# A change to a kernel

A Trainium2 kernel in Tile. Each change is traced through the code before it is run; then its result is given, and at the end why.

## The inputs

From the reference program:

~~~python
kernel_name = 'mk_pixart_resid_d1_seqx_r4_b2ca75'
~~~

The reference program's inputs, by name, type and shape:

~~~text
x: float32 [2, 1024, 256]
cond_1024: float32 [2, 256]
ctx_1024: float32 [2, 77, 256]
L0_xcond_attn1_wq: float32 [256, 1024]
L0_xcond_attn1_wk: float32 [256, 1024]
L0_xcond_attn1_wv: float32 [256, 1024]
L0_xcond_attn1_wo: float32 [1024, 256]
L0_xcond_attn1_bo: float32 [256]
L0_xcond_attn2_wq: float32 [256, 1024]
L0_xcond_attn2_wk: float32 [256, 1024]
L0_xcond_attn2_wv: float32 [256, 1024]
L0_xcond_attn2_wo: float32 [1024, 256]
L0_xcond_attn2_bo: float32 [256]
L0_xcond_ff_w1: float32 [256, 2048]
L0_xcond_ff_b1: float32 [2048]
L0_xcond_ff_w2: float32 [1024, 256]
L0_xcond_ff_b2: float32 [256]
L0_xcond_norm1_w: float32 [256, 512]
L0_xcond_norm1_b: float32 [512]
L0_xcond_norm2_w: float32 [256, 512]
L0_xcond_norm2_b: float32 [512]
L0_xcond_norm3_w: float32 [256, 512]
L0_xcond_norm3_b: float32 [512]
L0_ffn_w1: float32 [1024, 256]
L0_ffn_b1: float32 [1024]
L0_ffn_w2: float32 [256, 1024]
L0_ffn_b2: float32 [256]
~~~

## The kernel

This version passes the check below. Parts that the changes do not touch are left out, as marked.

~~~python
from contextlib import ExitStack
import concourse.bass as bass
import concourse.tile as tile
from concourse import mybir
from concourse.masks import make_identity
from concourse._compat import with_exitstack
FP = mybir.dt.float32
BF = mybir.dt.bfloat16
I32 = mybir.dt.int32
AF = mybir.ActivationFunctionType
ALU = mybir.AluOpType
AX = mybir.AxisListType
ET = mybir.EngineType
P = 128
B, S, D = 2, 1024, 256
CTX = 77
H, DH = 16, 64
NP = H // 2
INNER = H * DH
DFF = 4 * D
F = 1024
NT = B * S // P
TB = S // P
DC = D // P
EPS = 1e-5
QSCALE = 1.0 / DH ** 0.5
MAGIC = 12582912.0
@with_exitstack
def block_kernel(ctx: ExitStack, tc: tile.TileContext, a: dict, out: bass.AP):
    nc = tc.nc
    PSUM = bass.MemoryType.PSUM
    def g(name):
        return a["L0_" + name]
    ps2 = ctx.enter_context(tc.tile_pool(name="ps2", bufs=2, space=PSUM))
    def two_banks(name):
        return ps2.tile([P, 1024], FP, tag="s", name=name)
    const = ctx.enter_context(tc.tile_pool(name="const", bufs=1))
    small = ctx.enter_context(tc.tile_pool(name="small", bufs=2))
    hpool = ctx.enter_context(tc.tile_pool(name="hT", bufs=2))
    w8 = ctx.enter_context(tc.tile_pool(name="w8", bufs=2))
    dram = ctx.enter_context(
        tc.tile_pool(name="dram", bufs=1, space=bass.MemoryType.DRAM)
    )
    r_sb = const.tile([P, NT, D], FP, name="r_sb")
    xv = a["x"].rearrange("b (t p) d -> p (b t) d", p=P)
    ident = const.tile([P, P], FP, name="ident")
    make_identity(nc, ident)
    ident_bf = const.tile([P, P], BF, name="ident_bf")
    nc.vector.tensor_copy(ident_bf, ident)
    ones = const.tile([P, P], FP, name="ones")
    nc.gpsimd.memset(ones, 1.0)
    NV = 32
    vecT = const.tile([P, NV], FP, name="vecT")
    scsh = const.tile([P, 3, 2, DC, B], FP, name="scsh")
    def load_row(name, n, pool=const):
        t = pool.tile([P, n], FP, name="row_" + name)
        nc.sync.dma_start(out=t, in_=g(name).partition_broadcast(P))
        return t
    def newton_rsqrt(dst, x, n):
        t = small.tile([P, n], FP, tag=f"nr{n}", name="nr")
        nc.vector.tensor_scalar(
            dst.bitcast(I32), x.bitcast(I32), -0.5, float(0x5F3759DF), ALU.mult, ALU.add
        )
        for _ in range(3):
            nc.vector.tensor_tensor(t, dst, dst, ALU.mult)
            nc.vector.scalar_tensor_tensor(t, t, -0.5, x, ALU.mult, ALU.mult)
            nc.vector.scalar_tensor_tensor(dst, t, 1.5, dst, ALU.add, ALU.mult)
    def normed(dst, src, mv, rstd, i):
        nc.vector.tensor_scalar(
            dst, src, mv[:, i, 0:1], rstd[:, i : i + 1], ALU.subtract, ALU.mult
        )
    class Norm:
        def __init__(self, n, b, xnp):
            self.n, self.b, self.xnp = n, b, xnp
            self.mv = small.tile([P, TB, 2], FP, tag="mv8", name="mv")
            self.r = small.tile([P, TB], FP, tag="r8", name="r8")
            self.nm = small.tile([P, TB], FP, tag="nm8", name="nm8")
            self.xn = {}
        def stats(self, t):
            st = small.tile([P, 6], FP, tag="st6", name="st")
            nc.vector.bn_stats(st, r_sb[:, self.b * TB + t, :])
            nc.vector.bn_aggr(self.mv[:, t, :], st)
        def root(self):
            w = small.tile([P, TB], FP, tag="w8", name="w8")
            nc.vector.tensor_scalar_add(w, self.mv[:, :, 1], EPS)
            newton_rsqrt(self.r, w, TB)
            nc.vector.scalar_tensor_tensor(
                self.nm, self.mv[:, :, 0], -1.0, self.r, ALU.mult, ALU.mult
            )
        def centred(self, t):
            half = t // 4
            if t % 4 == 0:
                self.xn[half] = self.xnp.tile([P, 4, D], FP, tag="xn", name="xn")
            nc.scalar.activation(
                self.xn[half][:, t % 4, :], r_sb[:, self.b * TB + t, :], AF.Identity,
                bias=self.nm[:, t : t + 1], scale=self.r[:, t : t + 1],
            )
        def turned(self, half, c, bank):
            if half == 0 and c == 0:
                self.hT = hpool.tile([P, DC, S], FP, tag="hT", name=f"h{self.n}T_{self.b}")
            for i in range(4):
                nc.tensor.transpose(
                    bank[:, i * P : (i + 1) * P],
                    self.xn[half][:, i, c * P : (c + 1) * P],
                    ident,
                )
            nc.scalar.activation(
                self.hT[:, c, half * 512 : (half + 1) * 512],
                bank,
                AF.Identity,
                bias=scsh[:, self.n, 1, c, self.b : self.b + 1],
                scale=scsh[:, self.n, 0, c, self.b : self.b + 1],
            )
    def add_row(t, n, row):
        v = r_sb[:, t : t + n, :]
        nc.gpsimd.tensor_tensor(v, v, row.unsqueeze(1).to_broadcast([P, n, D]), ALU.add)
    NU = B * NP * 2
    SLOTS = TB // 2
    LAG = 6
    gu_stack = ExitStack()
    gu = gu_stack.enter_context(tc.tile_pool(name="gu", bufs=2))
    with ExitStack() as sa:
        p1 = sa.enter_context(tc.tile_pool(name="self1", bufs=1))
        p2 = sa.enter_context(tc.tile_pool(name="self2", bufs=2))
        p3 = sa.enter_context(tc.tile_pool(name="self3", bufs=14))
        xnp = sa.enter_context(tc.tile_pool(name="xn1", bufs=2))
        psx = sa.enter_context(tc.tile_pool(name="psx", bufs=1, space=PSUM))
# ... lines 128 to 133 left out
        def load_pair(n):
            at = n % NP * P
            for held, w in ((wks, "wk"), (wqs, "wq")):
                held[n] = p2.tile([P, DC, P], FP, tag=w, name=w)
                nc.sync.dma_start(
                    out=held[n],
                    in_=g("xcond_attn1_" + w).rearrange("(c p) n -> p c n", p=P)[
                        :, :, at : at + P
                    ],
                )
        def load_wv(n):
            at = n % (NP // 2) * 256
            wvs[n] = p2.tile([P, DC, 256], FP, tag="wv", name="wv")
            nc.sync.dma_start(
                out=wvs[n],
                in_=g("xcond_attn1_wv").rearrange("(c p) n -> p c n", p=P)[:, :, at : at + 256],
            )
        def load_wo(n):
            at = n % (NP // 2) * 2
            wos[n] = p2.tile([P, 2, D], FP, tag="wo", name="wo")
            nc.sync.dma_start(
                out=wos[n],
                in_=g("xcond_attn1_wo").rearrange("(c p) n -> p c n", p=P)[:, at : at + 2, :],
            )
        vec = p1.tile([NV, P], FP, name="vec")
        nw0 = p2.tile([P, DC, 2 * D], FP, tag="pacc", name="nw0")
        nw12 = w8.tile([P, 2, DC, 2 * D], FP, tag="aT", name="nw12")
        nw = [nw0, nw12[:, 0, :, :], nw12[:, 1, :, :]]
        ctx_sb = w8.tile([CTX, B, D], FP, tag="aT", name="ctx_sb")
# ... lines 163 to 175 left out
        def load_x(t, n):
            nc.sync.dma_start(out=r_sb[:, t : t + n, :], in_=xv[:, t : t + n, :])
        def load_nw(n):
            nc.sync.dma_start(
                out=nw[n], in_=g(f"xcond_norm{n + 1}_w").rearrange("(c p) f -> p c f", p=P)
            )
# ... lines 182 to 194 left out
        bo2 = load_row("xcond_attn2_bo", D)
        ffb2 = load_row("xcond_ff_b2", D)
        nc.sync.dma_start(out=ctx_sb, in_=a["ctx_1024"].rearrange("b k d -> k b d"))
        def piece_bank(name):
            return psx.tile([P, 512], FP, tag="f", name=name)
        def project(b, pair, which, half):
            held, w = (qTs, wqs) if which == "q" else (kTs, wks)
            at = (b, pair)
            w = w[b * NP + pair]
            if half == 0:
                pool = w8 if which == "q" else p2
                held[at] = pool.tile([P, S], FP, tag=which + "T", name=which + "T")
            pp = piece_bank("pp")
            for c in range(DC):
                nc.tensor.matmul(
# ... lines 210 to 216 left out
            if which == "q":
                nc.scalar.mul(o, pp, QSCALE)
            else:
                nc.scalar.copy(o, pp)
        def values(b, grp, t):
            if t == 0:
                vs[b, grp] = w8.tile([P, TB, 2 * P], FP, tag="v", name="v")
            pp = piece_bank("pv1")
            for i in range(2):
                for c in range(DC):
                    nc.tensor.matmul(
                        pp[:, i * 256 : (i + 1) * 256],
                        lhsT=h1T[b][:, c, (t + i) * P : (t + i + 1) * P],
                        rhs=wvs[b * NP // 2 + grp][:, c, :],
                        start=(c == 0),
                        stop=(c == DC - 1),
                    )
            nc.scalar.copy(
                vs[b, grp][:, t : t + 2, :], pp.rearrange("p (t d) -> p t d", d=256)
            )
        def back_to_tokens(b, grp, t):
            aT = aTs[b, grp]
            po = piece_bank("po")
            for i in range(2):
                for pp in range(2):
                    nc.tensor.matmul(
                        po[:, i * D : (i + 1) * D],
                        lhsT=aT[:, pp, (t + i) * P : (t + i + 1) * P],
                        rhs=wos[b * NP // 2 + grp][:, pp, :],
                        start=(pp == 0),
                        stop=(pp == 1),
                    )
            rv = r_sb[:, b * TB + t : b * TB + t + 2, :]
            nc.vector.tensor_tensor(rv, po.rearrange("p (t d) -> p t d", d=D), rv, ALU.add)
        def place(u):
            return u // (2 * NP), u // 2 % NP, u % 2
        def scores(u, kb):
            b, pair, qh = place(u)
            sc = two_banks("sc")
            for j in range(2):
                rows = slice(j * DH, (j + 1) * DH)
                nc.tensor.matmul(
                    sc[:, j * 512 : (j + 1) * 512],
                    lhsT=kTs[b, pair][rows, kb * P : (kb + 1) * P],
                    rhs=qTs[b, pair][rows, qh * 512 : (qh + 1) * 512],
# ... lines 262 to 264 left out
            sT[u, kb] = p3.tile([P, 1024], FP, tag="sT", name="sT")
            return sc
        def running_max(u, kb, sc):
            if kb == 1:
                maccs[u] = p2.tile([P, 1024], FP, tag="macc", name="macc")
            if kb:
                old = sT[u, 0] if kb == 1 else maccs[u]
                nc.vector.tensor_tensor(maccs[u], old, sc, ALU.max)
        def max_transposed(u):
            mt = two_banks("mt")
            for i in range(8):
                at = slice(i * P, (i + 1) * P)
                nc.tensor.transpose(mt[:, at], maccs[u][:, at], ident)
            mcols[u] = small.tile([P, 8], FP, tag="mcol", name="mcol")
            nc.vector.tensor_reduce(
                mcols[u], mt.rearrange("q (n k) -> q n k", k=P), AX.X, ALU.max
            )
            del maccs[u]
        def max_everywhere(u):
            mbs[u] = psx.tile([P, 1024], FP, tag="mb", name="mb")
            for i in range(8):
                nc.tensor.transpose(
                    mbs[u][:, i * P : (i + 1) * P],
                    mcols[u][:, i : i + 1].to_broadcast([P, P]),
                    ident,
                )
        def shifted(u, kb):
            nc.vector.tensor_tensor(sT[u, kb], sT[u, kb], mbs[u], ALU.subtract)
        def exponential(u, kb):
            t = sT[u, kb]
            nc.scalar.activation(t, t, AF.Exp)
            if u == NU - 1:
                return
            if kb == 1:
                paccs[u] = p2.tile([P, 1024], FP, tag="pacc", name="pacc")
            if kb:
                old = sT[u, 0] if kb == 1 else paccs[u]
                nc.gpsimd.tensor_tensor(paccs[u], old, t, ALU.add)
        def times_v(u, kb):
            b, pair, qh = place(u)
            if kb == 0:
                pavs[u] = psx.tile([P, 512], FP, tag="av", name="pav")
            for j in range(2):
# ... lines 308 to 314 left out
                )
            del sT[u, kb]
        def home(u):
            b, pair, qh = place(u)
            return aTs[b, pair // 2][:, pair % 2, qh * 512 : (qh + 1) * 512]
        def evacuated(u):
            b, pair, qh = place(u)
            if pair % 2 == 0 and qh == 0:
                aTs[b, pair // 2] = w8.tile([P, 2, S], FP, tag="aT", name="aT")
            nc.scalar.copy(home(u), pavs.pop(u))
        def sums_by_ones(tot, src, start, stop):
            for j in range(2):
                nc.tensor.matmul(
                    tot[j * DH : (j + 1) * DH, :512],
                    lhsT=ones[:, :DH],
                    rhs=src[:, j * 512 : (j + 1) * 512],
                    start=start,
                    stop=stop,
                )
        def summed(u):
            if u in paccs:
                tots[u] = two_banks("tot")
                sums_by_ones(tots[u], paccs.pop(u), True, True)
            rinvs[u] = p1.tile([P, 512], FP, tag="rinv", name="rinv")
            nc.scalar.copy(rinvs[u], tots.pop(u)[:, :512])
        def inverted(u, part):
            at = slice(part * P, (part + 1) * P)
            nc.vector.reciprocal(rinvs[u][:, at], rinvs[u][:, at])
        def normalised(u):
            nc.gpsimd.tensor_tensor(home(u), home(u), rinvs.pop(u), ALU.mult)
        h1T, mvs, rws, xns, pts = {}, {}, {}, {}, {}
        def first_stats(b, half):
            st = small.tile([P, 4, 6], FP, tag="st4", name="st")
            mv = mvs[b, half] = p1.tile([P, 4, 2], FP, tag="mv4", name="mv", bufs=4)
            rw = rws[b, half] = p1.tile([P, 3, 4], FP, tag="rw4", name="rw", bufs=4)
            for i in range(4):
                nc.vector.bn_stats(st[:, i, :], r_sb[:, b * TB + 4 * half + i, :])
                nc.vector.bn_aggr(mv[:, i, :], st[:, i, :])
            nc.vector.tensor_scalar(rw[:, 0, :], mv[:, :, 1], 1.0 + EPS, EPS * EPS, ALU.mult, ALU.add)
            nc.vector.tensor_scalar_add(rw[:, 1, :], mv[:, :, 1], EPS)
        def first_root(b, half):
            mv, rw = mvs[b, half], rws[b, half]
            nc.scalar.sqrt(rw[:, :2, :], rw[:, :2, :])
            nc.vector.reciprocal(rw[:, :2, :], rw[:, :2, :])
            nc.vector.scalar_tensor_tensor(
                rw[:, 2, :], mv[:, :, 0], -1.0, rw[:, 0, :], ALU.mult, ALU.mult
            )
        def first_xn(b, half, on_act):
            xn = xns[b, half] = xnp.tile([P, 4, D], FP, tag="xn", name="xn")
            mv, rw = mvs[b, half], rws[b, half]
            for i in range(4):
                src = r_sb[:, b * TB + 4 * half + i, :]
                if on_act:
                    nc.scalar.activation(
                        xn[:, i, :], src, AF.Identity,
                        bias=rw[:, 2, i : i + 1], scale=rw[:, 0, i : i + 1],
                    )
                else:
                    normed(xn[:, i, :], src, mv, rw[:, 0, :], i)
        def first_turned(b, half):
            if b not in h1T:
                h1T[b] = hpool.tile([P, DC, S], FP, tag="hT", name=f"h1T_{b}")
            pt = pts[b, half] = two_banks("pt_ln")
            for c in range(DC):
                for i in range(4):
                    at = c * 512 + i * P
                    nc.tensor.transpose(
                        pt[:, at : at + P], xns[b, half][:, i, c * P : (c + 1) * P], ident
                    )
        def first_T(b, half):
            pt = pts.pop((b, half))
            for c in range(DC):
                nc.scalar.activation(
                    h1T[b][:, c, half * 512 : (half + 1) * 512],
                    pt[:, c * 512 : (c + 1) * 512],
                    AF.Identity,
                    bias=scsh[:, 0, 1, c, b : b + 1],
                    scale=scsh[:, 0, 0, c, b : b + 1],
                )
        def first_y(b, half):
            for i in range(4):
                v = r_sb[:, b * TB + 4 * half + i, :]
                nc.gpsimd.tensor_scalar(
                    v, v, mvs[b, half][:, i, 0:1], rws[b, half][:, 1, i : i + 1],
                    ALU.subtract, ALU.mult,
                )
        def shift_scale(n):
            pe = piece_bank("pe")
            for oc in range(4):
                for c in range(DC):
# ... lines 405 to 418 left out
        HK = H * CTX
        HALF = HK // 2
        REST = HALF - 4 * P
        KB = B * CTX
        GU = 10 * D
        gd = [dram.tile([P, DC, HK], FP, name=f"gd{b}") for b in range(B)]
        ud = [dram.tile([HK, D], FP, name=f"ud{b}") for b in range(B)]
        cT = const.tile([P, DC, B, CTX], FP, name="cT")
        cross_home = [gu.tile([P, GU], FP, tag="gu", name=f"cw{i}") for i in range(2)]
        class CrossPair:
            def __init__(self, pair):
                self.pair = pair
                home, at = cross_home[pair % 2], 0
                def part(n):
                    nonlocal at
                    at += n
                    return home[:, at - n : at]
                self.w = {k: part(DC * P) for k in ("wk", "wv", "wq")}
                self.wo = part(D)
                self.kv, self.wqT = part(2 * KB), part(D)
                self.g, self.u = part(DC * KB), part(B * D)
                assert at <= GU
            def load(self):
                at = self.pair * P
                for k, t in self.w.items():
                    nc.sync.dma_start(
                        out=t.rearrange("p (c n) -> p c n", c=DC),
                        in_=g("xcond_attn2_" + k).rearrange("(c p) n -> p c n", p=P)[
                            :, :, at : at + P
                        ],
                    )
                nc.sync.dma_start(out=self.wo, in_=g("xcond_attn2_wo")[at : at + P, :])
            def keys_values(self):
                pk = piece_bank("pk2")
                for i, k in enumerate(("wk", "wv")):
                    for c in range(DC):
                        nc.tensor.matmul(
                            pk[:, i * KB : (i + 1) * KB],
                            lhsT=self.w[k][:, c * P : (c + 1) * P],
                            rhs=cT[:, c, :, :].rearrange("p b k -> p (b k)"),
                            start=(c == 0),
                            stop=(c == DC - 1),
                        )
                nc.scalar.copy(self.kv, pk[:, : 2 * KB])
            def queries_turned(self):
                pt = piece_bank("pt_wq")
                for c in range(DC):
                    at = slice(c * P, (c + 1) * P)
                    nc.tensor.transpose(pt[:, at], self.w["wq"][:, at], ident)
                nc.scalar.mul(self.wqT, pt[:, :D], QSCALE)
            def g_head(self, j):
                rows = slice(j * DH, (j + 1) * DH)
                pg = piece_bank("pg")
                for c in range(DC):
                    nc.tensor.matmul(
# ... lines 474 to 479 left out
                nc.scalar.copy(self.g, pg[:, : DC * KB])
                at = (2 * self.pair + j) * CTX
                gv = self.g.rearrange("p (c b k) -> p c b k", c=DC, b=B)
                for b in range(B):
                    nc.sync.dma_start(out=gd[b][:, :, at : at + CTX], in_=gv[:, :, b, :])
            def u_head(self, j):
                rows = slice(j * DH, (j + 1) * DH)
                pu = piece_bank("pu2")
                for b in range(B):
                    nc.tensor.matmul(
                        pu[:CTX, b * D : (b + 1) * D],
                        lhsT=self.kv[rows, KB + b * CTX : KB + (b + 1) * CTX],
                        rhs=self.wo[rows, :],
                        start=True,
                        stop=True,
                    )
                nc.scalar.copy(self.u[:CTX, :], pu[:CTX, :])
                at = (2 * self.pair + j) * CTX
                for b in range(B):
                    nc.sync.dma_start(
                        out=ud[b][at : at + CTX, :], in_=self.u[:CTX, b * D : (b + 1) * D]
                    )
        def context_turned():
            for b in range(B):
                pt = piece_bank("pt_c")
                for c in range(DC):
                    nc.tensor.transpose(
                        pt[:, c * P : c * P + CTX],
                        ctx_sb[:, b, c * P : (c + 1) * P],
                        ident[:CTX, :CTX],
                    )
                nc.vector.tensor_copy(
                    cT[:, :, b, :], pt[:, : DC * P].rearrange("p (c k) -> p c k", k=P)[:, :, :CTX]
                )
        Gs, Us = {}, {}
        def load_g(b):
            Gs[b] = gu.tile([P, GU], FP, tag="gu", name="G")[:, : DC * HK].rearrange(
                "p (c k) -> p c k", c=DC
            )
            nc.sync.dma_start(out=Gs[b], in_=gd[b])
        def load_u(b):
            Us[b] = gu.tile([P, GU], FP, tag="gu", name="U").rearrange("p (c d) -> p c d", d=D)
            for half in range(2):
                at = half * HALF
                nc.sync.dma_start(
                    out=Us[b][:, half * 5 : half * 5 + 4, :],
                    in_=ud[b][at : at + 512, :].rearrange("(c p) d -> p c d", p=P),
                )
                nc.sync.dma_start(
                    out=Us[b][:REST, half * 5 + 4, :], in_=ud[b][at + 512 : at + HALF, :]
                )
        norms, prs2 = {}, {}
        HB = 4
        def cross_scores(n, half):
            b, qb = n // TB, n % TB
            hT = norms[1, b].hT
            sc = two_banks("sc2")
            for i in range(2):
                at = (half * 2 + i) * HB * CTX
                for c in range(DC):
                    nc.tensor.matmul(
                        sc[:, i * 512 : i * 512 + HB * CTX],
                        lhsT=hT[:, c, qb * P : (qb + 1) * P],
                        rhs=Gs[b][:, c, at : at + HB * CTX],
                        start=(c == 0),
                        stop=(c == DC - 1),
                    )
            sv = sc.rearrange("p (i x) -> p i x", i=2)[:, :, : HB * CTX].rearrange(
                "p i (h k) -> p i h k", k=CTX
            )
            m = small.tile([P, 2, HB], FP, tag="m8", name="m8")
            nc.vector.tensor_reduce(m, sv, AX.X, ALU.max)
            prs2[n, half] = p3.tile([P, 1024], FP, tag="sT", name="pr2")
            ph = prs2[n, half][:, :HALF].rearrange("p (h k) -> p h k", k=CTX)
            nc.vector.tensor_tensor(
                ph.rearrange("p (i h) k -> p i h k", i=2),
                sv,
                m.unsqueeze(3).to_broadcast([P, 2, HB, CTX]),
                ALU.subtract,
            )
            nc.scalar.activation(ph, ph, AF.Exp)
            tot = small.tile([P, 2 * HB], FP, tag="t8", name="t8")
            nc.vector.tensor_reduce(tot, ph, AX.X, ALU.add)
            nc.vector.reciprocal(tot, tot)
            nc.gpsimd.tensor_tensor(
                ph, ph, tot.unsqueeze(2).to_broadcast([P, 2 * HB, CTX]), ALU.mult
            )
        pT2s = {}
        def cross_turned(n, part):
            pt = psx.tile([P, 1024], FP, tag="mb", name="pt_a") if part == 0 else piece_bank("pt_b")
            i, w = 0, REST if part else P
            for half in range(2):
                for c in ([4] if part else range(4)):
                    nc.tensor.transpose(
                        pt[:w, i * P : (i + 1) * P],
                        prs2[n, half][:, c * P : c * P + w],
                        ident,
                    )
                    i += 1
            t = pT2s[n, part] = p3.tile([P, 1024], FP, tag="sT", name="pT2")
            if part == 0:
                nc.scalar.copy(t[:, :512], pt[:, :512])
                nc.vector.tensor_copy(t[:, 512:], pt[:, 512:])
            else:
                nc.scalar.copy(t[:w, : 2 * P], pt[:w, : 2 * P])
                del prs2[n, 0], prs2[n, 1]
        def cross_out(n):
            b = n // TB
            po = psx.tile([P, 512], FP, tag="av", name="po2")
            for half in range(2):
                for c in range(5):
                    part, i, w = (1, half, REST) if c == 4 else (0, half * 4 + c, P)
                    nc.tensor.matmul(
                        po[:, :D],
                        lhsT=pT2s[n, part][:w, i * P : (i + 1) * P],
                        rhs=Us[b][:w, half * 5 + c, :],
                        start=(half + c == 0),
                        stop=(half == 1 and c == 4),
                    )
            rv = r_sb[:, n, :]
            nc.vector.tensor_tensor(rv, po[:, :D], rv, ALU.add)
            del pT2s[n, 0], pT2s[n, 1]
        def norm_piece(n, b, half, c):
            norms[n, b].turned(half, c, piece_bank("pt_n"))
        def norm_begin(n, b):
            norms[n, b] = Norm(n, b, xnp)
        pieces, inner, extras = {}, {}, {}
        def at_slot(held, slot, *job):
            held.setdefault(slot, []).append(job)
        NG = B * NP // 2
        NS = NU * SLOTS
        for n in range(NG):
            b, grp = n // (NP // 2), n % (NP // 2)
            at = 4 * SLOTS * n
            for k in range(4):
                which, half = "kq"[k // 2], k % 2
                pieces[at + k if n else at + 4 + k] = (project, b, 2 * grp + 1, which, half)
                pieces[at + (25 if n < NG - 1 else 23) + k] = (back_to_tokens, b, grp, 2 * k)
                if n:
                    pieces[at + ((-9, -8, -3, -2) if n > 1 else (-8, -7, -3, -2))[k]] = (
                        project, b, 2 * grp, which, half
                    )
                pieces[at + (-1, 4, 5, 6)[k] if n else at + k] = (values, b, grp, 2 * k)
            if n + 1 < NG:
                at_slot(extras, at + 1, load_pair, 2 * n + 2)
# ... lines 625 to 630 left out
        extras[2] += [(first_y, 1, 0), (first_turned, 1, 0), (first_T, 1, 0), (first_root, 1, 1),
                      (first_xn, 1, 1, True)]
        extras[3] = [(first_y, 1, 1), (first_turned, 1, 1), (first_T, 1, 1), (add_row, TB, TB, bo1)]
        extras[4] = [(shift_scale, 1)]
        extras[5] = [(shift_scale, 2)]
        extras[6] = [(context_turned,)]
        crosses = [CrossPair(pair) for pair in range(NP)]
        slots = iter(range(9, NS, 2))
        for pair, x in enumerate(crosses):
            at_slot(extras, max(7, 12 * pair - 4), x.load)
            for job in ((x.keys_values,), (x.queries_turned,), (x.g_head, 0), (x.u_head, 0),
                        (x.g_head, 1), (x.u_head, 1)):
                at_slot(inner, next(slots), *job)
        first = 78
        at_slot(extras, first - 1, norm_begin, 1, 0)
        for t in range(TB):
            at_slot(extras, first + t, lambda t=t: norms[1, 0].stats(t))
            at_slot(extras, first + 9 + t, lambda t=t: norms[1, 0].centred(t))
            if t % 2:
                at_slot(extras, first + 18 + t, add_row, t - 1, 2, bo2)
        at_slot(extras, first + 8, lambda: norms[1, 0].root())
        for k in range(4):
            at_slot(inner, first + 18 + 2 * k, norm_piece, 1, 0, k // 2, k % 2)
        at_slot(extras, 112, load_g, 0)
        at_slot(extras, 112, load_u, 0)
        for slot, n, half in ((NS, 0, 0), (NS, 0, 1), (NS + 1, 1, 0), (NS + 2, 1, 1),
                              (NS + 3, 2, 0), (NS + 4, 2, 1)):
            at_slot(inner, slot, cross_scores, n, half)
        for n in range(2):
            for job in ((cross_turned, n, 0), (cross_turned, n, 1), (cross_out, n)):
                at_slot(inner, NS + 6 + n, *job)
        pv = psx.tile([P, 512], FP, tag="f", name="pv")
        nc.tensor.transpose(pv[:, :NV], vec, ident[:NV, :NV])
        nc.vector.tensor_copy(vecT, pv[:, :NV])
        first_stats(0, 0)
        first_root(0, 0)
        first_xn(0, 0, True)
        first_y(0, 0)
        shift_scale(0)
        first_turned(0, 0)
        first_T(0, 0)
        first_stats(0, 1)
        first_root(0, 1)
        first_xn(0, 1, False)
        first_y(0, 1)
        project(0, 0, "k", 0)
        first_turned(0, 1)
        project(0, 0, "q", 0)
        first_T(0, 1)
        add_row(0, TB, bo1)
        for slot in range(NS + 11):
            u, q = slot // SLOTS, slot % SLOTS
            new = [(u, 2 * q + i, scores(u, 2 * q + i)) for i in range(2)] if slot < NS else []
            for v, kb, sc in new:
                nc.scalar.copy(sT[v, kb], sc)
            v = slot // SLOTS - 1 if q else slot // SLOTS - 2
            old = [(v, 2 * ((q - 1) % SLOTS) + i) for i in range(2)] if 0 <= v < NU else []
            for at in old:
                shifted(*at)
                exponential(*at)
            for v, kb, sc in new:
                running_max(v, kb, sc)
            if slot < NS:
                for job in inner.pop(slot, []):
                    job[0](*job[1:])
            w, k = (slot - LAG) // SLOTS, (slot - LAG) % SLOTS
            if 0 <= w < NU:
                for i in range(2):
                    if w == NU - 1:
                        if k + i == 0:
                            tots[w] = piece_bank("tot_last")
                        sums_by_ones(tots[w], sT[w, 2 * k + i], k + i == 0, k == SLOTS - 1 and i == 1)
                    times_v(w, 2 * k + i)
                if k == SLOTS - 1:
                    evacuated(w)
            if q == 0 and 0 <= u - 1 < NU:
                max_transposed(u - 1)
            if slot == NS + 5:
                summed(NU - 1)
                for part in range(4):
                    inverted(NU - 1, part)
                normalised(NU - 1)
            elif q == 2 and 0 <= u - 2 < NU - 1:
                summed(u - 2)
                inverted(u - 2, 0)
            elif q == 3 and 0 <= u - 2 < NU - 1:
                inverted(u - 2, 1)
                if u - 2 == NU - 2:
                    for part in range(2, 4):
                        inverted(u - 2, part)
                    normalised(u - 2)
            elif q == 0 and 0 <= u - 3 < NU - 2:
                inverted(u - 3, 2)
                inverted(u - 3, 3)
                normalised(u - 3)
            for job in extras.pop(slot, []):
                job[0](*job[1:])
            if slot >= NS:
                for job in inner.pop(slot, []):
                    job[0](*job[1:])
            if slot in pieces:
                pieces[slot][0](*pieces[slot][1:])
            if q == 0 and 0 <= u - 1 < NU:
                max_everywhere(u - 1)
        assert not extras and not inner and max(pieces) < NS + 11
        after = {}
        norm_begin(1, 1)
        for t in range(TB):
            at_slot(after, 3 if t < 4 else 4, lambda t=t: norms[1, 1].stats(t))
            at_slot(after, 5 if t < 4 else 6, lambda t=t: norms[1, 1].centred(t))
        at_slot(after, 4, lambda: norms[1, 1].root())
        for k in range(4):
            at_slot(after, 6 + k // 2, norm_piece, 1, 1, k // 2, k % 2)
            at_slot(after, 7, add_row, TB + 2 * k, 2, bo2)
        at_slot(after, 8, norm_begin, 2, 0)
        for t in range(TB):
            at_slot(after, 9 + t // 4, lambda t=t: norms[2, 0].stats(t))
            at_slot(after, 11 + t // 4, lambda t=t: norms[2, 0].centred(t))
            if t % 2:
                at_slot(after, 13, add_row, t - 1, 2, ffb2)
        at_slot(after, 10, lambda: norms[2, 0].root())
        for k in range(4):
            at_slot(after, 12 + k // 2, norm_piece, 2, 0, k // 2, k % 2)
        ffw1 = []
        for c in range(DC):
            t = w8.tile([P, 2 * DFF], FP, tag="v", name=f"ffw1_{c}")
            nc.sync.dma_start(out=t, in_=g("xcond_ff_w1")[c * P : (c + 1) * P, :])
            ffw1.append(t)
        ffw2 = w8.tile([P, DFF // P, D], FP, tag="aT", name="ffw2")
        nc.sync.dma_start(out=ffw2, in_=g("xcond_ff_w2").rearrange("(c p) n -> p c n", p=P))
        w1T = w8.tile([P, DC, F], BF, tag="qT", name="w1T")
        w2T = w8.tile([P, F // P, D], BF, tag="qT", name="w2T")
        raws = {}
        for name in ("w1", "w2"):
            raws[name] = [
                p2.tile([P, 1024], FP, tag="kT" if name == "w1" else "pacc", name="raw")
                for _ in range(2)
            ]
            for i in range(2):
                if name == "w1":
                    src = g("ffn_w1").rearrange("(c p) d -> p c d", p=P)[:, 4 * i : 4 * i + 4, :]
                    dst = raws[name][i].rearrange("p (c d) -> p c d", d=D)
                else:
                    src = g("ffn_w2")[i * P : (i + 1) * P, :]
                    dst = raws[name][i]
                nc.sync.dma_start(out=dst, in_=src)
        sws, wqs8 = {}, {}
        def ternary_scale(name):
            part = small.tile([P, 2], FP, tag="wpart", name="wpart")
# ... lines 780 to 783 left out
            nc.vector.tensor_tensor(part[:, 0:1], part[:, 0:1], part[:, 1:2], ALU.add)
            pm = piece_bank("pm")
            nc.tensor.matmul(pm[:, 0:1], lhsT=ones, rhs=part[:, 0:1], start=True, stop=True)
            sw = sws[name] = const.tile([P, 1], FP, name="sw_" + name)
            nc.vector.tensor_scalar(sw, pm[:, 0:1], 1.0 / (F * D), 1e-5, ALU.mult, ALU.max)
            inv = small.tile([P, 1], FP, tag="winv", name="winv")
            nc.vector.reciprocal(inv, sw)
            wqs8[name] = p2.tile([P, 2048], BF, tag="macc", name="wq")
# ... lines 792 to 795 left out
        def ternary_round(name):
            for i in range(2):
                nc.vector.tensor_scalar(
                    wqs8[name][:, i * 1024 : (i + 1) * 1024], raws[name][i], MAGIC, None,
                    ALU.subtract,
                )
        def ternary_turned(name, k):
            wq = wqs8[name]
            pt = psx.tile([P, 8, P], BF, tag="f", name="pt_w")
            for i in range(8):
                if name == "w1":
                    at = i * D + k * P
                else:
                    at = i % 2 * F + (4 * k + i // 2) * P
                nc.tensor.transpose(pt[:, i, :], wq[:, at : at + P], ident_bf)
            if name == "w1":
                nc.scalar.copy(w1T[:, k, :], pt.rearrange("p f q -> p (f q)"))
            else:
                nc.scalar.copy(
                    w2T[:, 4 * k : 4 * k + 4, :].rearrange("p a d -> p (a d)"),
                    pt.rearrange("p f q -> p (f q)"),
                )
        for i, name in enumerate(("w1", "w2")):
            at_slot(after, 10 + i, ternary_scale, name)
            at_slot(after, 13 + i, ternary_round, name)
            at_slot(after, 14 + i, ternary_turned, name, 0)
            at_slot(after, 14 + i, ternary_turned, name, 1)
        for n in range(3, NT + 1):
            if n < NT:
                cross_scores(n, 0)
            cross_turned(n - 1, 0)
            if n < NT:
                cross_scores(n, 1)
                if n == TB - 1:
                    load_g(1)
            cross_turned(n - 1, 1)
            cross_out(n - 1)
            if n - 1 == TB - 1:
                load_u(1)
            for job in after.pop(n, []):
                job[0](*job[1:])
        for job in after.pop(NT + 1, []):
            job[0](*job[1:])
        assert not after
        h3T = [norms[2, 0].hT]
    gu_stack.close()
    pst = ctx.enter_context(tc.tile_pool(name="pst", bufs=2, space=PSUM))
    psa = ctx.enter_context(tc.tile_pool(name="psa", bufs=2, space=PSUM))
    def bank_t(shape=(P, 512), dt=FP, name="t"):
        return pst.tile(list(shape), dt, tag="t", name=name)
    def bank_a(name="acc"):
        return psa.tile([P, 512], FP, tag="a", name=name)
    sw1, sw2 = sws["w1"], sws["w2"]
    with tc.tile_pool(name="glu", bufs=2) as gp, tc.manual_schedule(engines={ET.PE}):
# ... lines 850 to 852 left out
        for t in range(TB):
            norm3.stats(t)
        norm3.root()
        for t in range(TB):
            norm3.centred(t)
        for t in range(0, TB, 2):
            add_row(TB + t, 2, ffb2)
        ov = out.rearrange("b (t p) d -> p (b t) d", p=P)
        class Piece:
            def __init__(self, t0, n):
                self.t0, self.n = t0, n
                self.gT = gp.tile([P, DFF // P, 512], FP, tag="gT", name="gT")
            def glu(self, f):
                n, b = self.n * P, self.t0 // TB
                at0 = self.t0 % TB * P
                pu = two_banks("pu")
                for k in range(2):
                    for c in range(DC):
# ... lines 871 to 878 left out
                ge = gp.tile([P, 512], FP, tag="ge", name="ge", bufs=3)
# ... lines 880 to 886 left out
            def glu_out(self, k):
                po = bank_a("po3")
                for i in range(2):
                    for f in range(DFF // P):
                        nc.tensor.matmul(
                            po[:, i * D : (i + 1) * D],
                            lhsT=self.gT[:, f, (k + i) * P : (k + i + 1) * P],
                            rhs=ffw2[:, f, :],
# ... lines 895 to 899 left out
                xw = gp.tile([P, 2, D], FP, tag="xw", name="xw")
                nc.sync.dma_start(out=xw, in_=xv[:, at : at + 2, :])
                nc.vector.tensor_tensor(rv, po.rearrange("p (t d) -> p t d", d=D), rv, ALU.add)
                nc.gpsimd.tensor_tensor(rv, xw, rv, ALU.add)
                if k + 2 == self.n:
                    self.inner_scales()
            def scales(self, am, sw, name):
                qs = small.tile([P, 4], FP, tag="qs" + name, name="qs")[:, : self.n]
                inv = small.tile([P, 4], FP, tag="inv" + name, name="inv")[:, : self.n]
                nc.vector.tensor_scalar_max(am, am, 1e-5)
                nc.vector.reciprocal(qs, am)
                nc.vector.tensor_scalar_mul(qs, qs, 127.0)
                nc.vector.tensor_scalar(inv, am, 1.0 / 127.0, sw, ALU.mult, ALU.mult)
                return qs, inv
            def integers(self, dst, src, scale):
                n = src.free_size()
                tmp = gp.tile([P, n], FP, tag=f"tmp{n}", name="tmp")
                nc.scalar.activation(tmp, src, AF.Copy, scale=scale)
                nc.gpsimd.tensor_scalar(tmp, tmp, 127.0, -128.0, ALU.min, ALU.max)
                nc.vector.tensor_scalar(dst, tmp, MAGIC, MAGIC, ALU.add, ALU.subtract)
            def inner_scales(self):
                n = self.n
                am = small.tile([P, 4], FP, tag="am1", name="am1")[:, :n]
                st = small.tile([P, 4, 6], FP, tag="st", name="st")
                mv = small.tile([P, 4, 2], FP, tag="mv", name="mv")
                r = small.tile([P, 4], FP, tag="r12", name="r12")[:, :n]
                w = small.tile([P, 4], FP, tag="w12", name="w12")[:, :n]
# ... lines 927 to 933 left out
                self.z = gp.tile([P, 4, D], FP, tag="z", name="z")
# ... lines 935 to 944 left out
                self.qz = gp.tile([P, 4, D], BF, tag="qz", name="qz")
                for i in range(n):
                    self.integers(self.qz[:, i, :], self.z[:, i, :], qs[:, i : i + 1])
                self.hg = gp.tile([P, 4, F], FP, tag="hg", name="hg", bufs=1)
                self.ssq = small.tile([P, 4], FP, tag="ssq", name="ssq")[:, :n]
                self.am2 = small.tile([P, 4], FP, tag="am2", name="am2")[:, :n]
            def turn_z(self):
                pt = bank_t((P, 4, DC, P), BF, "pt_z")
                for i in range(self.n):
                    for c in range(DC):
                        nc.tensor.transpose(
                            pt[:, i, c, :], self.qz[:, i, c * P : (c + 1) * P], ident_bf
                        )
                self.zT = gp.tile([P, 4, DC, P], BF, tag="zT", name="zT")
                nc.scalar.copy(self.zT[:, : self.n], pt[:, : self.n])
            def inner(self, i):
                pu = two_banks("pu1")
                for half in range(2):
                    for c in range(DC):
# ... lines 964 to 975 left out
                sq = gp.tile([P, F], BF, tag="sq", name="sq", bufs=1)
# ... lines 977 to 980 left out
                if i + 1 == self.n:
                    rms = small.tile([P, 4], FP, tag="rms", name="rms")[:, : self.n]
# ... lines 983 to 988 left out
                    for k in range(self.n):
                        self.qh[k] = gp.tile([P, F // P, P], BF, tag="qh", name="qh", bufs=4)
# ... lines 991 to 995 left out
            def turn_h(self, i):
                pt = bank_t((P, F // P, P), BF, "pt_q")
                for k in range(F // P):
                    nc.tensor.transpose(pt[:, k, :], self.qh[i][:, k, :], ident_bf)
                self.hqT = getattr(self, "hqT", {})
                self.hqT[i] = gp.tile([P, F // P, P], BF, tag="hqT", name="hqT")
                nc.scalar.copy(self.hqT[i], pt)
            def outer(self, i):
                po = bank_a("po4")
                for f in range(F // P):
                    nc.tensor.matmul(
                        po[:, :D],
                        lhsT=self.hqT[i][:, f, :],
                        rhs=w2T[:, f, :],
# ... lines 1010 to 1013 left out
                nc.vector.scalar_tensor_tensor(
                    r_sb[:, t, :], po[:, :D], self.inv2[:, i : i + 1], r_sb[:, t, :],
                    ALU.mult, ALU.add,
                )
                if i % 2:
                    nc.sync.dma_start(out=ov[:, t - 1 : t + 1, :], in_=r_sb[:, t - 1 : t + 1, :])
        PIECES = [(0, 4), (4, 4), (8, 4), (12, 2), (14, 2)]
        now, later = 0.0, []
        def follow(p, ready):
            n = p.n
            for k in range(0, n, 2):
                later.append((ready + k / 2, lambda k=k: p.glu_out(k), 1.0))
            ready += n / 2 + 2.0 + 0.6 * n
            later.append((ready, p.turn_z, 0.2))
            for i in range(n):
                later.append((ready + 0.8 + i / 2, lambda i=i: p.inner(i), 0.25))
            ready += 0.8 + n / 2 + 4.0
            for i in range(n + 1):
                if i < n:
                    later.append((ready + i / 2, lambda i=i: p.turn_h(i), 0.2))
                if i:
                    later.append((ready + i / 2, lambda i=i: p.outer(i - 1), 0.25))
        def catch_up(limit):
            nonlocal now
            later.sort(key=lambda job: job[0])
            while later and later[0][0] <= limit:
                ready, job, cost = later.pop(0)
                job()
                now = max(now, ready) + cost
        for t0, n in PIECES:
            p = Piece(t0, n)
            for f in range(DFF // P):
                p.glu(f)
                now += n / 4
                if t0 == 0 and f >= 4:
                    norm3.turned((f - 4) // 2, f % 2, bank_t(name="pt_n"))
                    if f == 7:
# ... lines 1051 to 1054 left out
_X = ["attn1_wq", "attn1_wk", "attn1_wv", "attn1_wo", "attn1_bo",
# ... lines 1056 to 1058 left out
_INS = (["x", "cond_1024", "ctx_1024"] + ["L0_xcond_" + n for n in _X]
        + ["L0_ffn_w1", "L0_ffn_b1", "L0_ffn_w2", "L0_ffn_b2"])
def kernel(**inputs):
# ... lines 1062 to 1068 left out
    for name in _INS:
        v = _np.ascontiguousarray(inputs[name])
        arrays[f"in_{name}_dram"] = v
        args[name] = nc.dram_tensor(
            f"in_{name}_dram", v.shape, _mybir.dt.from_np(v.dtype), kind="ExternalInput"
        ).ap()
    o = nc.dram_tensor("out_0_dram", (B, S, D), FP, kind="ExternalOutput").ap()
    with _tile.TileContext(nc) as tc:
        block_kernel(tc, args, o)
    r = _run(nc, [arrays], core_ids=[0])
    return r.results[0]["out_0_dram"]
~~~

## The check

Each version is built for the chip and then run in the instruction-level simulator with its race detector on. The run must end, and the outputs must be finite and agree with the reference within bounds. A version can fail by a data race, a semaphore race, a deadlock, NaN or inf, wrong values, a read of memory that it has not written, or a refusal by the build. The simulator fills memory that was never written with NaN and refuses most reads of bytes that still belong to an earlier tile. Tile gives a tile its slot at its first write; tiles of one tag take their slots in the order in which the code first writes them, while other ready work may be reordered; a deadlock over slots is found when the kernel is built.

## Change 1, to the kernel above

~~~diff
--- before.py
+++ after.py
@@ -236,7 +236,8 @@
             )
         def back_to_tokens(b, grp, t):
             aT = aTs[b, grp]
-            po = piece_bank("po")
+            last = (b, grp) == (B - 1, NP // 2 - 1)
+            po = two_banks("po_last")[:, :512] if last else piece_bank("po")
             for i in range(2):
                 for pp in range(2):
                     nc.tensor.matmul(
@@ -528,7 +529,7 @@
                 nc.sync.dma_start(
                     out=Us[b][:REST, half * 5 + 4, :], in_=ud[b][at + 512 : at + HALF, :]
                 )
-        norms, prs2 = {}, {}
+        norms, prs2, scs2 = {}, {}, {}
         HB = 4
         def cross_scores(n, half):
             b, qb = n // TB, n % TB
@@ -544,6 +545,9 @@
                         start=(c == 0),
                         stop=(c == DC - 1),
                     )
+            scs2[n, half] = sc
+        def cross_shifted(n, half):
+            sc = scs2.pop((n, half))
             sv = sc.rearrange("p (i x) -> p i x", i=2)[:, :, : HB * CTX].rearrange(
                 "p i (h k) -> p i h k", k=CTX
             )
@@ -557,7 +561,11 @@
                 m.unsqueeze(3).to_broadcast([P, 2, HB, CTX]),
                 ALU.subtract,
             )
+        def cross_exp(n, half):
+            ph = prs2[n, half][:, :HALF]
             nc.scalar.activation(ph, ph, AF.Exp)
+        def cross_divided(n, half):
+            ph = prs2[n, half][:, :HALF].rearrange("p (h k) -> p h k", k=CTX)
             tot = small.tile([P, 2 * HB], FP, tag="t8", name="t8")
             nc.vector.tensor_reduce(tot, ph, AX.X, ALU.add)
             nc.vector.reciprocal(tot, tot)
@@ -596,9 +604,11 @@
                         start=(half + c == 0),
                         stop=(half == 1 and c == 4),
                     )
+            del pT2s[n, 0], pT2s[n, 1]
+            return po
+        def cross_added(n, po):
             rv = r_sb[:, n, :]
             nc.vector.tensor_tensor(rv, po[:, :D], rv, ALU.add)
-            del pT2s[n, 0], pT2s[n, 1]
         def norm_piece(n, b, half, c):
             norms[n, b].turned(half, c, piece_bank("pt_n"))
         def norm_begin(n, b):
@@ -653,12 +663,8 @@
             at_slot(inner, first + 18 + 2 * k, norm_piece, 1, 0, k // 2, k % 2)
         at_slot(extras, 112, load_g, 0)
         at_slot(extras, 112, load_u, 0)
-        for slot, n, half in ((NS, 0, 0), (NS, 0, 1), (NS + 1, 1, 0), (NS + 2, 1, 1),
-                              (NS + 3, 2, 0), (NS + 4, 2, 1)):
-            at_slot(inner, slot, cross_scores, n, half)
-        for n in range(2):
-            for job in ((cross_turned, n, 0), (cross_turned, n, 1), (cross_out, n)):
-                at_slot(inner, NS + 6 + n, *job)
+        tail = {NS: [(0, 0)], NS + 1: [(0, 1)], NS + 2: [(1, 0)], NS + 3: [(1, 1)],
+                NS + 4: [(2, 0)], NS + 5: [(2, 1)]}
         pv = psx.tile([P, 512], FP, tag="f", name="pv")
         nc.tensor.transpose(pv[:, :NV], vec, ident[:NV, :NV])
         nc.vector.tensor_copy(vecT, pv[:, :NV])
@@ -685,14 +691,22 @@
                 nc.scalar.copy(sT[v, kb], sc)
             v = slot // SLOTS - 1 if q else slot // SLOTS - 2
             old = [(v, 2 * ((q - 1) % SLOTS) + i) for i in range(2)] if 0 <= v < NU else []
+            for job in inner.pop(slot, []):
+                job[0](*job[1:])
+            if slot > NS:
+                for at in tail.get(slot, []):
+                    cross_scores(*at)
             for at in old:
                 shifted(*at)
                 exponential(*at)
             for v, kb, sc in new:
                 running_max(v, kb, sc)
-            if slot < NS:
-                for job in inner.pop(slot, []):
-                    job[0](*job[1:])
+            if slot > NS:
+                for at in tail.get(slot, []):
+                    cross_shifted(*at)
+                    cross_exp(*at)
+                for at in tail.get(slot - 1, []):
+                    cross_divided(*at)
             w, k = (slot - LAG) // SLOTS, (slot - LAG) % SLOTS
             if 0 <= w < NU:
                 for i in range(2):
@@ -725,32 +739,40 @@
                 normalised(u - 3)
             for job in extras.pop(slot, []):
                 job[0](*job[1:])
-            if slot >= NS:
-                for job in inner.pop(slot, []):
-                    job[0](*job[1:])
+            if slot == NS:
+                cross_scores(0, 0)
+                max_everywhere(u - 1)
+                cross_shifted(0, 0)
+                cross_exp(0, 0)
+            if slot in (NS + 6, NS + 7):
+                n = slot - NS - 6
+                cross_turned(n, 0)
+                cross_turned(n, 1)
+                cross_added(n, cross_out(n))
             if slot in pieces:
                 pieces[slot][0](*pieces[slot][1:])
-            if q == 0 and 0 <= u - 1 < NU:
+            if q == 0 and 0 <= u - 1 < NU - 1:
                 max_everywhere(u - 1)
         assert not extras and not inner and max(pieces) < NS + 11
         after = {}
         norm_begin(1, 1)
         for t in range(TB):
-            at_slot(after, 3 if t < 4 else 4, lambda t=t: norms[1, 1].stats(t))
-            at_slot(after, 5 if t < 4 else 6, lambda t=t: norms[1, 1].centred(t))
-        at_slot(after, 4, lambda: norms[1, 1].root())
+            at_slot(after, 3 + t // 3, lambda t=t: norms[1, 1].stats(t))
+            at_slot(after, 5 + (t + 2) // 4, lambda t=t: norms[1, 1].centred(t))
+        at_slot(after, 5, lambda: norms[1, 1].root())
+        after[5].insert(2, after[5].pop())
         for k in range(4):
             at_slot(after, 6 + k // 2, norm_piece, 1, 1, k // 2, k % 2)
             at_slot(after, 7, add_row, TB + 2 * k, 2, bo2)
         at_slot(after, 8, norm_begin, 2, 0)
         for t in range(TB):
-            at_slot(after, 9 + t // 4, lambda t=t: norms[2, 0].stats(t))
-            at_slot(after, 11 + t // 4, lambda t=t: norms[2, 0].centred(t))
+            at_slot(after, 8 + t // 2, lambda t=t: norms[2, 0].stats(t))
+            at_slot(after, 12 + t // 4, lambda t=t: norms[2, 0].centred(t))
             if t % 2:
-                at_slot(after, 13, add_row, t - 1, 2, ffb2)
-        at_slot(after, 10, lambda: norms[2, 0].root())
+                at_slot(after, 14, add_row, t - 1, 2, ffb2)
+        at_slot(after, 11, lambda: norms[2, 0].root())
         for k in range(4):
-            at_slot(after, 12 + k // 2, norm_piece, 2, 0, k // 2, k % 2)
+            at_slot(after, 13 + k // 2, norm_piece, 2, 0, k // 2, k % 2)
         ffw1 = []
         for c in range(DC):
             t = w8.tile([P, 2 * DFF], FP, tag="v", name=f"ffw1_{c}")
@@ -823,15 +845,24 @@
         for n in range(3, NT + 1):
             if n < NT:
                 cross_scores(n, 0)
+                cross_shifted(n, 0)
             cross_turned(n - 1, 0)
             if n < NT:
+                cross_exp(n, 0)
+                cross_divided(n, 0)
                 cross_scores(n, 1)
+                cross_shifted(n, 1)
                 if n == TB - 1:
                     load_g(1)
             cross_turned(n - 1, 1)
-            cross_out(n - 1)
+            if n < NT:
+                cross_exp(n, 1)
+            po = cross_out(n - 1)
             if n - 1 == TB - 1:
                 load_u(1)
+            if n < NT:
+                cross_divided(n, 1)
+            cross_added(n - 1, po)
             for job in after.pop(n, []):
                 job[0](*job[1:])
         for job in after.pop(NT + 1, []):
~~~

### Trace

1. The diff, hunk by hunk.
   - `back_to_tokens`: for (b, grp) = (1, 3), `po` moves from psx tag "f" to the first bank of a ps2 "s" tile.
   - `cross_scores` is split into `cross_scores`, `cross_shifted`, `cross_exp` and `cross_divided`; a dict `scs2` carries the PSUM tile between them.
   - `cross_out` returns `po`; `cross_added` does the residual add to `r_sb`.
   - The `inner` entries at NS and later go; a dict `tail` and the branches `slot == NS` and `slot in (NS + 6, NS + 7)` replace them.
   - Slot loop: `inner` jobs run before `shifted`; tail scores, shift, exp and divide are added; `max_everywhere(31)` moves inside the `slot == NS` branch.
   - `after` schedule: stats, centred and root of norms[1, 1] and norms[2, 0] move, and `after[5].insert(2, after[5].pop())` is added.
   - Final n loop: the split pieces are interleaved.

2. `po_last`. Last pieces: n = 7, at = 112, slots 135 to 138, t = 0, 2, 4, 6. Could the bank be wrong? `[:, :512]` of a [P, 1024] FP tile is 2 KiB, exactly one bank, and each matmul writes 256 columns in it. The reader is a VectorE add with one PSUM input. The s tile is allocated and consumed within one piece, so the two-slot rotation moves on. PSUM totals stay at 4 banks for ps2 and 1 + 2 + 1 for psx, which is 8. The Trainium skill's PSUM page gives 8 banks per partition. It fits.

3. Slot loop at slot 128: u = 32, q = 0, `old` = (30, 6), (30, 7). `shifted` reads mbs[30] for the last time. Then `times_v(30, 4)` and `(30, 5)`, `max_transposed(31)`, and the NS branch: `cross_scores(0, 0)` writes the second s slot, `max_everywhere(31)` writes mb after mbs[30]'s last readers, then `cross_shifted(0, 0)` and `cross_exp(0, 0)`. The closing test `u - 1 < NU - 1` is 31 < 31, false, so mbs[31] is written once. Its first reader is `shifted(31, 0)` at slot 129.

4. Does the s tag jam? Order from 128: mt, sc2(0,0); 129: sc2(0,1), which needs mt, freed by its `tensor_reduce`; 130: sc2(1,0), which needs sc2(0,0), freed by its `cross_shifted` at 128; then `tot` of u = 30, which needs sc2(0,1), freed at 129. Slots 131 to 133 hold one sc2 each, shifted in the same slot. No request waits on a later reader.

5. Does the sT tag exceed 14? At 129, before `times_v(30, 6)` and `(30, 7)`, live tiles are sT[30, 6..7], sT[31, 0..7], and prs2 (0,0) and (0,1): 12. At 130 the peak before releases is 8 + 3 = 11. At 133 sT[31, 6..7] plus six prs2 make 8. All under 14.

6. `cross_divided` follows one slot behind: at 129 it takes (0,0); at 134 it takes `tail[133]` = (2,1). Slot 134 then turns n = 0, and 135 turns n = 1. `tot_last` holds tag "f" from 130 to `summed(31)` at 133. No piece lies in 130 to 133, since n = 6's back_to_tokens end at 124. `av` passes from pavs[31], evacuated at 133, to po2 at 134.

7. `inner` moved ahead of `shifted`. Jobs run at 9, 11, ..., 103 plus norm_piece at 96, 98, 100, 102. Loads come in `extras` at 7, 8, 20, ..., before their pair's first job. The centred jobs end at 94, before 96. Nothing an inner job reads is written by `shifted` or `running_max` in the same slot. The hidden part of `g_head` does not change.

8. Final loop, n = 3: scores and shift (3,0), turned (2,0), exp and divide (3,0), scores and shift (3,1), turned (2,1), exp (3,1), out(2), divide (3,1), added(2). Each prs2 is exponentiated after it is written and divided before iteration n + 1 turns it. `cross_exp` now covers 616 contiguous columns, the same elements. At n = 7, `load_g(1)` follows the last scores on Gs[0]; at n = 8, `load_u(1)` follows `cross_out(7)`. These hold.

9. The `after` schedule for norms[1, 1], by hand. The loop body queues stats(t) at `3 + t // 3`, then centred(t) at `5 + (t + 2) // 4`.
   - t = 0: stats at 3, centred at 5. t = 1: stats at 3, centred at 5.
   - t = 2: stats at 3, centred at 6. t = 3 to 5: stats at 4, centred at 6.
   - t = 6: stats at 5, centred at 7. t = 7: stats at 5, centred at 7.
   
   `held.setdefault(slot, []).append(job)` keeps arrival order, so `after[5]` is [centred 0, centred 1, stats 6, stats 7]. Then root is appended: five entries.

10. What does `after[5].insert(2, after[5].pop())` make of it? The pop removes root; the insert puts it at index 2. The result is [centred 0, centred 1, root, stats 6, stats 7]. Could any earlier root have filled the tiles? `norm_begin(1, 1)` only calls `tile()` for mv8, r8 and nm8. `self.r` and `self.nm` are written nowhere but in `root`, and this norm's only root is this one. At n = 5 the list runs in order: `job[0](*job[1:])`.

11. So centred(0) issues `nc.scalar.activation(... bias=self.nm[:, t : t + 1], scale=self.r[:, t : t + 1])` when nothing has written nm or r of this Norm. Does Tile put root first? It tracks dependencies in the traced order: a read traced before a write makes the write wait for the read, never the reverse. Then root reads `self.mv[:, :, 1]`, all eight columns, with columns 6 and 7 not yet written by stats 6 and 7. That is a second read of unwritten bytes.

12. Could those bytes hold harmless old data? `small` has bufs=2, and norms[1, 0] is the first user of tags r8, nm8 and mv8; norms[1, 1] is the second, so its slots would be fresh. Even a reused slot would hold another tile's data. Both fall under the same rule.

13. norms[2, 0]: norm_begin at 8 precedes stats(0) at 8; stats end at 11 (t = 6, 7), root is appended to 11 after them, and centred runs at 12 and 13. norm_piece at 13 and 14 follows its centred jobs, and add_row at 14 follows the last centred. Token 7's cross add is in iteration 8 before its jobs. This norm is ordered properly.

14. Weighing. The slot loop, tags, PSUM banks and the split softmax hold. The fault is certain on every schedule: in `after[5]`, centred 0 and 1 precede the root that writes their scale and bias, and root precedes stats 6 and 7. The forecast is a read of never-written memory, met first at centred(0) of norms[1, 1]. A refusal by the build over a tile without a slot, or NaN seen further on, is the lesser possibility.

Verdict before the run: it reads memory that it has not written, or goes out of bounds (chance of passing: 3 in 100).

### Result

The version read memory that it had not written, or went out of bounds.

~~~text
RuntimeError: Attempt to read data for sbuf tensor nm8_5493 (id: 561) accessed memory that's uninitialized
~~~

## Trying a fix

Steps 9 to 11 found it: `nm8_5493` is the `nm` of norms[1, 1], which centred(0) reads as its bias before `root` writes it. Entries 5 must run stats 6, stats 7, root, centred 0, centred 1; norms[2, 0] already has that order.

~~~diff
--- before.py
+++ after.py
@@ -761,5 +761,5 @@
             at_slot(after, 5 + (t + 2) // 4, lambda t=t: norms[1, 1].centred(t))
         at_slot(after, 5, lambda: norms[1, 1].root())
-        after[5].insert(2, after[5].pop())
+        after[5] = after[5][2:] + after[5][:2]
         for k in range(4):
             at_slot(after, 6 + k // 2, norm_piece, 1, 1, k // 2, k % 2)
~~~

The five entries rotate by two, so both statistics precede `root` and both centred jobs follow it. Centred 2 to 5 stay at 6, before the turns of half 0, and no tile is added: `xn` still has two halves in two slots. The remaining risk is a fault in the split softmax or the slot loop that the first stop hid, but the tags and banks count out there, so a pass is likely. Chance of passing: 87 in 100.

The patched version passed the check.

The run confirms that the rotated order cures the fault: the check passed, though the patched version was not run on a chip. Each job keeps its slot. The slices rely on two centred entries leading `after[5]`; one loop that queues all the stats, then root, then a second loop that queues centred would mend it without them. Queuing root ahead of the present single loop would not, because root would then stand before stats 6 and 7. The other hunks passed together; none was tested alone.

## Why change 1 failed

Jobs in a slot list are traced in list order, and by the code a read traced before its write gets no dependency on that write. So every producer has to stand ahead of its readers in `after[5]`. Before the change root was in slot 4, after all eight stats and before centred in slot 5. A chip would be harmed too: by the code, tiles 0 and 1 of batch 1 would be scaled and shifted by whatever the bytes held, and tiles 6 and 7 by a root taken from unfilled `mv` columns.

The trace in hindsight. The forecast was right. Steps 9 to 11 decided it: the queue order of `after[5]`, worked out by hand, then the check that only `root` writes `nm` and `r`. The message bears out step 12: the bytes were unwritten, not an earlier tile's. The second read in step 11, of `mv` columns 6 and 7, was not reached in the failing run; the patched version does not have it, since its root follows both stats. The verdict used no left-out line; step 7 noted the hidden part of `g_head` only as unchanged.

To carry over. When jobs are queued into slot lists, whether by append or by a move to an index, write each list out and check that every producer of a tile (here root, and the stats before it) stands ahead of its readers in the list.
